# A change to a kernel

A Trainium2 kernel in raw Bass. Each change is traced through the code before it is run; then its result is given, and at the end why.

## The inputs

The reference program's inputs, by name, type and shape:

~~~text
L0_attn_x: float32 [2, 1024, 256]
L0_attn_Wq: float32 [256, 256]
L0_attn_Wk: float32 [256, 256]
L0_attn_Wv: float32 [256, 256]
L0_attn_Wp: float32 [256, 256]
L0_attn_bp: float32 [256]
L0_ffn_W_fc: float32 [1024, 256]
L0_ffn_W_proj: float32 [256, 1024]
L1_attn_wq_a: float32 [192, 256]
L1_attn_q_a_ln_w: float32 [192]
L1_attn_wq_b: float32 [3072, 192]
L1_attn_wkv_a: float32 [128, 256]
L1_attn_kv_a_ln_w: float32 [64]
L1_attn_wkv_b: float32 [4096, 64]
L1_attn_wo: float32 [256, 2048]
L1_ffn_w1: float32 [704, 256]
L1_ffn_w2: float32 [704, 256]
L1_ffn_w3: float32 [256, 704]
~~~

## The kernel

This version passes the check below. Parts that the changes do not touch are left out, as marked.

~~~python
import concourse.bass as bass
from concourse import mybir
from contextlib import ExitStack
F32 = mybir.dt.float32
F32R = mybir.dt.float32r
BF16 = mybir.dt.bfloat16
ALU = mybir.AluOpType
ACT = mybir.ActivationFunctionType
AX = mybir.AxisListType
P = 128
B, T, E = 2, 1024, 256
NT = T // P
KE = E // P
HALF = 512
# ... lines 15 to 22 left out
TOK_B = TOK_G // 2
# ... lines 24 to 29 left out
QL, KL = 192, 64
# ... lines 31 to 43 left out
class Phase:
# ... lines 45 to 48 left out
    def sem(self, name):
        s = self.ctx.enter_context(self.nc.semaphore(f"{self.tag}_{name}"))
        self.sems.append(s)
        return s
    def part(self, tag):
# ... lines 54 to 108 left out
def act_high(e, banks, units, turned, high):
    for u, (srcs, hi, _) in enumerate(units):
        e.wait_ge(turned, u + 1)
        m, n = srcs[0].shape[-1], srcs[0].shape[0] * len(srcs)
        e.activation(hi, banks[u % len(banks)][0:m, 0:n], ACT.Copy).then_inc(high, 1)
def dve_low(e, banks, units, high, low):
    for u, (srcs, hi, lo) in enumerate(units):
# ... lines 116 to 119 left out
        e.tensor_tensor(lo, banks[u % len(banks)][0:m, 0:n], hi[0:m].bitcast(F32), ALU.subtract).then_inc(low, 1)
# ... lines 121 to 155 left out
def weights0(nc, C, W, Wq, Wk, Wv, Wp, Wfc, Wproj):
    with Phase(nc, "w0") as ph:
# ... lines 158 to 198 left out
        with nc.Block() as block:
# ... lines 200 to 214 left out
            def _(e):
                link = chained(e, step)
                def ternary(src, dst, came, made):
# ... lines 218 to 226 left out
                    link(e.tensor_tensor(pos[:, :, :], pos[:, :, :], neg[:, :, :], ALU.subtract))
# ... lines 228 to 237 left out
def layer_norm_engines(ph, C, x, came, xn, xt_h, xt_l, banks):
# ... lines 239 to 247 left out
    def dve(e, link):
# ... lines 249 to 259 left out
        for tt in range(NT):
            e.tensor_scalar(xn[:, tt, :], x[:, tt, :], mv[:, tt, 0:1], rstd[:, tt:tt + 1],
                            ALU.subtract, ALU.mult).then_inc(S["xn_ready"], 1)
# ... lines 263 to 270 left out
def project0(ph, C, W, b, x_in, xt_h, xt_l, x, qk_d, v_d, bias, bp):
# ... lines 272 to 286 left out
    def sync(e):
# ... lines 288 to 291 left out
        for mt in range(4):
# ... lines 293 to 295 left out
            for part, stage in ((0, stage_h), (1, stage_l)):
                e.dma_start(qk_d[part, mt * P:(mt + 1) * P, bass.ds(b * T, T)], stage[:, mt, :].bitcast(F32)).then_inc(stored, 16)
# ... lines 298 to 310 left out
    def project_tensor(e, n):
# ... lines 312 to 317 left out
        if kind == "qk":
            m, t = slice(mt * P, (mt + 1) * P), slice(c * HALF, (c + 1) * HALF)
            ins = accumulate(e, bank[:, :], three_products(
                [(W.qk_h[:, k, m], W.qk_l[:, k, m], xt_h[:, k, t], xt_l[:, k, t]) for k in range(KE)]))
        else:
            for i in range(2):
                t = slice((2 * c + i) * P, (2 * c + i + 1) * P)
# ... lines 325 to 327 left out
    def project_scalar(e, n):
        kind, mt, c = jobs[n]
        e.wait_ge(product, n + 1)
        if kind == "qk":
            e.activation(stage_h[:, mt, c * HALF:(c + 1) * HALF], banks[n % 2][:, :], ACT.Copy,
                         scale=factor(mt)).then_inc(high, 1)
        else:
            e.activation(stage_v[:, c, :], banks[n % 2][:, :], ACT.Copy).then_inc(high, 1)
    def project_vector(e, n):
        kind, mt, c = jobs[n]
        if kind == "qk":
            e.wait_ge(high, n + 1)
            at = slice(c * HALF, (c + 1) * HALF)
            e.scalar_tensor_tensor(out=stage_l[:, mt, at], in0=banks[n % 2][:, :], scalar=factor(mt),
                                   in1=stage_h[:, mt, at].bitcast(F32), op0=ALU.mult,
                                   op1=ALU.subtract).then_inc(low, 1)
# ... lines 344 to 349 left out
def feed0(ph, C, W, before, b, xt_h, xt_l, x, bias, acc_d):
# ... lines 351 to 359 left out
        ph.sem(n) for n in ("up", "relu", "squared", "high", "low", "fourth", "joined"))
    down, sums, root, step, biased, added, out = (
        ph.sem(n) for n in ("down", "sums", "root", "step", "biased", "added", "out"))
# ... lines 363 to 366 left out
    def tensor(e):
        def lift(n):
# ... lines 369 to 371 left out
            t = slice(c * HALF, (c + 1) * HALF)
# ... lines 373 to 375 left out
        def drop(c):
# ... lines 377 to 379 left out
            for i in range(4):
                tt = 4 * c + i
                q = slice(i * P, (i + 1) * P)
# ... lines 383 to 389 left out
                e.matmul(ssq[:, tt:tt + 1], total[:, c, i * P:(i + 1) * P], C.ones[:, 0:1],
                         start=True, stop=True).then_inc(sums, 1)
        for n in range(len(jobs)):
            if n < before.jobs:
                before.project_tensor(e, n)
            lift(n)
            if n == before.jobs:
                drop(0)
        drop(NCH - 1)
    def scalar(e):
        def round_h(n):
            c, m = jobs[n]
            e.wait_ge(squared, n + 1)
            e.activation(h_h[:, c, m, :], h[:, n % RING, :], ACT.Copy).then_inc(high, 1)
            if n >= RING:
                e.wait_ge(joined, n - RING + 1)
            e.activation(sq[:, n % RING, :], h[:, n % RING, :], ACT.Square).then_inc(fourth, 1)
        for n, (c, m) in enumerate(jobs):
            if n < before.jobs:
                before.project_scalar(e, n)
            e.wait_ge(up, n + 1)
            if n >= RING:
                e.wait_ge(squared, n - RING + 1)
            e.activation(r[:, n % RING, :], up_banks[n % 2][:, :], ACT.Relu).then_inc(relu, 1)
            if n >= 2:
                round_h(n - 2)
        for n in range(len(jobs) - 2, len(jobs)):
            round_h(n)
        e.wait_ge(step, 1)
        e.activation(rms[:, :], ms[:, :], ACT.Sqrt).then_inc(root, 1)
    def gpsimd(e):
        for n, (c, m) in enumerate(jobs):
            e.wait_ge(relu, n + 1)
            if n >= RING:
                e.wait_ge(high, n - RING + 1)
                e.wait_ge(low, n - RING + 1)
                e.wait_ge(fourth, n - RING + 1)
            e.tensor_tensor(h[:, n % RING, :], r[:, n % RING, :], r[:, n % RING, :], ALU.mult).then_inc(squared, 1)
    def vector(e):
        for tt in range(NT):
            e.tensor_tensor(x[:, tt, :], x[:, tt, :], bias[:, :], ALU.add).then_inc(biased, 1)
        def join(n):
            c, m = jobs[n]
            e.wait_ge(high, n + 1)
            e.tensor_tensor(h_l[:, c, m, :], h[:, n % RING, :], h_h[:, c, m, :].bitcast(F32),
                            ALU.subtract).then_inc(low, 1)
            e.wait_ge(fourth, n + 1)
            if m == 0:
                e.tensor_copy(total[:, c, :], sq[:, n % RING, :]).then_inc(joined, 1)
            else:
                e.wait_ge(joined, n)
                e.tensor_tensor(total[:, c, :], total[:, c, :], sq[:, n % RING, :], ALU.add).then_inc(joined, 1)
        for n in range(len(jobs) + 2):
            if n < before.jobs:
                before.project_vector(e, n)
            if n >= 2:
                join(n - 2)
        e.wait_ge(sums, NT)
        e.tensor_scalar(ms[:, :], ssq[:, 0:NT], 1.0 / HID0, RMS0_EPS, ALU.mult, ALU.add).then_inc(step, 1)
        e.wait_ge(root, 1)
        e.reciprocal(rms[:, :], rms[:, :]).then_inc(step, 1)
        e.wait_ge(step, 2)
        e.wait_ge(down, NT)
        e.wait_ge(biased, NT)
        for tt in range(NT):
            e.scalar_tensor_tensor(out=x[:, tt, :], in0=down_bank[tt][:, (tt % 2) * E:(tt % 2 + 1) * E],
                                   scalar=rms[:, tt:tt + 1], in1=x[:, tt, :],
                                   op0=ALU.mult, op1=ALU.add).then_inc(added, 1)
    def sync(e):
        acc = acc_d[b].rearrange("(t p) m -> p t m", p=P)
        for n in range(NT // 2):
            t = slice(2 * n, 2 * n + 2)
            e.wait_ge(added, 2 * n + 2)
            e.dma_start(acc[:, t, :], x[:, t, :]).then_inc(out, 16)
        e.wait_ge(out, 16 * (NT // 2))
    return Programs(tensor=tensor, scalar=scalar, gpsimd=gpsimd, vector=vector, sync=sync)
class Core:
    def __init__(self, heads, groups):
        self.heads, self.groups = heads, groups
        self.steps = [(c, hd, 2 * c + i) for c in range(NQC) for hd in range(heads) for i in range(2)]
# ... lines 470 to 476 stand in the diff
    def wide(self, t):
        return sum(self.steps[x % self.SG][2] >= 4 for x in range(t))
    @staticmethod
    def n_units(i):
        return (i + 4) // 4
    def unit0(self, t):
        return t // self.SG * self.UG + sum(self.units[:t % self.SG])
    def iterate(self, e, slot, tail):
        n_it = self.groups // 2
        for t in range(self.SI):
            slot(0, t, False, False)
        for n in range(1, n_it - 1):
            for t in range(self.SI):
                slot(n, t, True, False)
        for t in range(self.SI + tail):
            slot(n_it - 1, t, True, True)
def wait_place(e, core, n, t, later, ot_out):
    tt = t - core.out_lag
    if later and 0 <= tt < core.SI and (tt + 1) % core.per_chunk == 0 and core.steps[tt % core.SG][0] == 0:
        e.wait_ge(ot_out[tt // core.SG], n * 16)
class Soft:
    def __init__(self, ph, core):
        self.core = core
        self.p = ph.sb("p", [P, NPB, T])
        self.pt = ph.sb("pt", [P, 2, core.heads, NT, QC])
        self.nm = ph.sb("nm", [P, NST])
        self.part = ph.sb("part", [P, NST])
        self.halved = ph.sem("halved")
        self.l = ph.sb("l", [P, NST])
        self.rl = ph.sb("rl", [P, NST])
        self.scored = ph.sem("scored")
        self.maxed = ph.sem("maxed")
        self.exped = ph.sem("exped")
        self.recip = ph.sem("recip")
        self.gate = ph.sem("gate")
        self.normed = ph.sem("normed")
        self.turned = ph.sem("turned")
        self.ev_dve = ph.sem("ev_dve")
        self.ev_act = ph.sem("ev_act")
        self.pv = ph.sem("pv")
        self.o_out = ph.sem("o_out")
def softmax_dve(e, C, s, n, t, later):
    core = s.core
    S = n * core.SI + t
    evacuate(e, C, s, n, t, later, 0)
    if t < core.SI:
        c, hd, i = core.steps[t % core.SG]
        e.wait_ge(s.scored, S + 1)
        k = t % NST
        k0, k1 = i // 4 * HALF, (i + 1) * P
        so_far = -MASKED
        if k0:
            so_far = s.part[:, k:k + 1]
            e.tensor_reduce(so_far, C.score[t % 2][:, 0:k0], AX.X, ALU.min).then_inc(s.halved, 1)
            e.wait_ge(s.halved, n * core.wide(core.SI) + core.wide(t + 1))
        tail = C.score[t % 2][:, k0:k1]
        e.tensor_tensor_reduce(out=tail, in0=tail, in1=C.mask_a[:, HALF - (k1 - k0):HALF], scale=1.0,
                               scalar=so_far, op0=ALU.add, op1=ALU.min,
                               accum_out=s.nm[:, k:k + 1]).then_inc(s.maxed, 1)
    if (t >= 1 or later) and t - 1 < core.SI:
        k = (t - 1) % NST
        e.wait_ge(s.exped, S)
        e.reciprocal(s.rl[:, k:k + 1], s.l[:, k:k + 1]).then_inc(s.recip, 1)
def evacuate(e, C, s, n, t, later, parity):
    core = s.core
    tt = t - LAG - (1 - parity)
    if (tt < 0 and not later) or tt >= core.SI:
        return
    c, hd, i = core.steps[tt % core.SG]
    u0 = core.unit0(tt % core.SI) + (0 if tt >= 0 else -2 * core.UG)
    mine = s.ev_act if parity else s.ev_dve
    cc = tt // core.SG * NQC + c
    for w in range(core.n_units(i)):
        if (u0 + w) % 2 != parity:
            continue
        U = n * 2 * core.UG + u0 + w
        e.wait_ge(s.turned, U + 1)
        if later or cc >= 2:
            e.wait_ge(s.pv, n * 2 * NQC + cc - 1)
        k0, k1 = 4 * w, min(4 * w + 4, i + 1)
        dst = s.pt[:, c % 2, hd, k0:k1, (i % 2) * P:(i % 2 + 1) * P]
        src = C.turn[parity][:, 0:(k1 - k0) * P].rearrange("p (k q) -> p k q", q=P)
        if parity:
            e.activation(dst, src, ACT.Copy).then_inc(mine, 1)
# ... lines 561 to 567 left out
        c, hd, i = core.steps[t % core.SG]
# ... lines 569 to 579 left out
    c, hd, i = core.steps[t % core.SG]
# ... lines 581 to 585 left out
def softmax_pe(e, C, s, n, t, later, score, value, width):
# ... lines 587 to 589 left out
        c, hd, i = core.steps[t % core.SG]
# ... lines 591 to 615 left out
    for j in range(core.pieces):
        tt = t - LAG - 2 - j
        if not ((tt >= 0 or later) and tt < core.SI and (tt + 1) % core.per_chunk == 0):
# ... lines 619 to 630 left out
        each = -(-n_k // core.pieces)
# ... lines 632 to 638 left out
def softmax_out(e, C, s, n, t, later, place):
    core = s.core
    tt = t - core.out_lag
    if (tt >= 0 or later) and tt < core.SI and (tt + 1) % core.per_chunk == 0:
# ... lines 643 to 645 left out
        e.activation(place(n, g, c), C.out[(g * NQC + c) % len(C.out)][:, 0:QC], ACT.Copy).then_inc(s.o_out, 1)
# ... lines 647 to 680 left out
        which = extra(at, g, t)
# ... lines 682 to 686 left out
    which = maxima_of(M_TURN, g, t)
# ... lines 688 to 699 left out
def attend0(nc, C, qk_d, v_d, ot_d, m_d):
    with Phase(nc, "a0") as ph:
        RM = 48
        raw = [ph.sb(f"raw_{n}", [P, H0, TOK_B]) for n in "qk"]
# ... lines 704 to 706 left out
        part = ph.sb("part", [P, G0, 4])
# ... lines 708 to 743 left out
        def rows(hd):
            return slice(64 * (hd // 2), 64 * (hd // 2) + 64)
        with nc.Block() as block:
            @block.sync
            def _(e):
                def load(g):
                    wait(e, ordered, 2 * g)
                    for m, parts in ((0, (0, 1, 0)), (1, (0, 0, 1))):
                        for blk in range(2):
                            for rep, part_ in enumerate(parts):
# ... lines 754 to 756 left out
                                e.dma_start(raw[m][r0:r0 + D0, :, :], src[:, :, at:at + TOK_B]).then_inc(landed[m], 16)
# ... lines 758 to 795 left out
            def _(e):
                def reorder(g):
                    wait(e, b_scored, (g - 2) * SLOTS)
                    for m in range(2):
                        e.wait_ge(landed[m], (g + 1) * 96)
                        src = raw[m][:, :, :].rearrange("p j t -> p t j")
# ... lines 802 to 815 left out
                e.memset(raw[0][:, :, :], 0.0).then_inc(cleared, 1)
# ... lines 817 to 833 left out
            def _(e):
                def free_a(*user):
                    r = AT_A[user] - len(a_banks)
                    if r >= 0:
# ... lines 838 to 840 left out
                        elif kind == "turn":
# ... lines 842 to 928 left out
            def _(e):
                def minimum(g, k):
# ... lines 931 to 934 left out
                    if i >= 4 and w == 0:
                        e.tensor_reduce(part[:, hd, i - 4:i - 3], bank[:, 0:n], AX.X, ALU.min).then_inc(a_maxed, 1)
                        return
                    so_far = -MASKED
                    if w:
                        e.wait_ge(a_maxed, g * SLOTS + k - 1)
                        so_far = part[:, hd, i - 4:i - 3]
# ... lines 942 to 944 left out
                def cut(g, c):
# ... lines 946 to 950 left out
                    e.tensor_tensor(m_hl[:, :, 1, :, :], src, m_hl[:, :, 0, :, :].bitcast(F32), ALU.subtract).then_inc(m_cut, 1)
# ... lines 952 to 959 left out
                e.memset(raw[1][:, :, :], -1.0).then_inc(cleared, 1)
# ... lines 961 to 976 left out
            def _(e):
# ... lines 978 to 985 left out
                def maxima_out(g, c):
                    e.wait_ge(m_turned, 2 * g + c + 1)
                    wait(e, m_saved, 16 * (2 * g + c))
                    e.activation(mt[:, :], bank_b("turn", g, c)[0:32, 0:P], ACT.Copy).then_inc(m_out, 1)
                def output(g, c):
                    e.wait_ge(pv, g * KEYS_B + (4, KEYS_B)[c])
                    wait(e, normed, 2 * g + 2 * c - 1)
                    e.activation(oraw[:, c, :], pv_bank[:, :], ACT.Copy).then_inc(o_out, 1)
# ... lines 994 to 1006 left out
def output0(ph, C, w_p, b, ot_d, acc_d, before):
# ... lines 1008 to 1016 left out
    def load(e):
        heads = ot_d[b * NG:(b + 1) * NG].rearrange("g p t -> p g t")
        for n in range(NT // 2):
            t = slice(2 * n * P, (2 * n + 2) * P)
# ... lines 1021 to 1029 left out
        for sem, value in before:
# ... lines 1031 to 1044 left out
def weights1(ph, C, W, wq_a, wkv_a, w1, w2, w3):
# ... lines 1046 to 1049 left out
    part = ph.sb("part", [P, 3])
# ... lines 1051 to 1084 left out
    def tensor(e):
        for m in range(3):
            e.wait_ge(parts, m + 1)
            e.matmul(C.banks[7][:, m:m + 1], C.ones[:, :], part[:, m:m + 1], start=True, stop=True).then_inc(totals, 1)
    def vector(e):
        link = chained(e, step)
        flat = [m[:, :, :].rearrange("p a c -> p (a c)") for m in mats]
        for m in range(3):
            e.wait_ge(came[m], 32 if m < 2 else 16)
            e.tensor_reduce(part[:, m:m + 1], flat[m], AX.X, ALU.add, apply_absolute_value=True).then_inc(parts, 1)
# ... lines 1095 to 1097 left out
        for m in range(3):
            link(e.tensor_scalar(neg[:, :], flat[m], -1.0, limit[:, m:m + 1], ALU.mult, ALU.is_gt))
            link(e.tensor_scalar(flat[m], flat[m], limit[:, m:m + 1], None, ALU.is_gt))
            link(e.tensor_tensor(flat[m], flat[m], neg[:, :], ALU.subtract))
# ... lines 1102 to 1118 left out
def fuse1(ph, C, W, before, q_ln, wq_b, wkv_b, wo, wf_d):
# ... lines 1120 to 1135 left out
    half = QL - P
    sizes = (P, half)
    turn_banks = C.banks[4:8]
    def load(e):
        e.dma_start(ln[:, 0:1], q_ln[0:P].rearrange("(p a) -> p a", a=1)).then_inc(came, 16)
        e.dma_start(ln[0:half, 1:2], q_ln[P:QL].rearrange("(p a) -> p a", a=1)).then_inc(came, 16)
        heads = wq_b.rearrange("(h r) l -> r h l", r=QHEAD)
        e.dma_start(nope[:, :, :], heads[0:NOPE, :, :]).then_inc(came, 16)
        for n, (hd, odd) in enumerate(((1, 0), (1, 1), (0, 0), (0, 1))):
# ... lines 1145 to 1150 left out
    def sync(e):
        for g in range(NG1):
# ... lines 1153 to 1155 left out
            for part in range(2):
                e.dma_start(wf_d[g][half * part:half * (part + 1), 2, :], wf[0:half, g % 2, 1, part, :]).then_inc(stored[g % 2], 16)
# ... lines 1158 to 1160 left out
        for sem, value in before.psum_free:
# ... lines 1162 to 1182 left out
    def vector(e):
        e.wait_ge(came, 16 * 9)
        for g in range(NG1):
# ... lines 1186 to 1191 left out
            for k, m in enumerate(sizes):
                e.wait_ge(high, 2 * g + k + 1)
                e.tensor_tensor(wf[0:m, g % 2, k, 1, :], f[0:m, g % 2, k, :], wf[0:m, g % 2, k, 0, :].bitcast(F32),
                                ALU.subtract).then_inc(low, 1)
    def scalar(e):
        for g in range(NG1):
            if g >= 2:
                e.wait_ge(stored[g % 2], 48 * (g // 2))
            for k, m in enumerate(sizes):
                e.wait_ge(scaled, 2 * g + k + 1)
                e.activation(wf[0:m, g % 2, k, 0, :], f[0:m, g % 2, k, :], ACT.Copy).then_inc(high, 1)
        act_high(e, turn_banks, units, turned, moved)
        for g in range(NG1):
            e.wait_ge(outp, g + 1)
            e.activation(W.wof[:, g, :], C.banks[2 + g % 2][:, 0:E], ACT.Copy).then_inc(kept, 1)
    return Programs(sync=load), Programs(sync=sync, tensor=tensor, vector=vector, scalar=scalar)
def project1(ph, C, W, b, acc_d, cos, sin, kv_ln, x, xt_h, xt_l, ql_h, ql_l, keys, v):
# ... lines 1209 to 1223 left out
    half = QL - P
    vs = ph.sb("vs", [P, NT, KL])
    units = [([qn[:, tt, k * P:(k + 1) * P] for tt in range(4 * c, 4 * c + 4)],
              ql_h[:, k, c * HALF:(c + 1) * HALF], ql_l[0:m, k, c * HALF:(c + 1) * HALF])
             for k, m in ((0, P), (1, half)) for c in range(NCH)]
# ... lines 1229 to 1238 left out
    def tensor(e):
        pe_ln(e)
        e.wait_ge(xt_ready, n_xt)
        for tt in range(NT):
            if tt >= 4:
                e.wait_ge(lat_out, tt - 3)
            t = slice(tt * P, (tt + 1) * P)
            accumulate(e, banks[tt % 4][:, 0:LAT], three_products(
                [(xt_h[:, k, t], xt_l[:, k, t], W.lat_h[:, k, :], W.lat_l[:, k, :]) for k in range(KE)])).then_inc(product, 1)
    def scalar(e):
        act_ln(e)
        for tt in range(NT):
            e.wait_ge(product, tt + 1)
            e.activation(lat[:, tt, :], banks[tt % 4][:, 0:LAT], ACT.Copy).then_inc(lat_out, 1)
# ... lines 1253 to 1265 left out
    def gpsimd(e):
        link = chained(e, pool_step)
        link(e.memset(ql_l[half:P, 1, :].bitcast(F32), 0.0))
# ... lines 1269 to 1274 left out
        for k, at in ((kk[0], KL), (kk[1], 0)):
            link(e.tensor_tensor(k[:, :, at:at + R], rot[:, 0, :, :], rot[:, 1, :, :], ALU.subtract))
# ... lines 1277 to 1294 left out
        for sem, value in before.psum_free:
# ... lines 1296 to 1302 left out
def feed1(ph, C, W, before, b, xt_h, xt_l, x, acc_d):
# ... lines 1304 to 1308 left out
        ph.sem(n) for n in ("up", "gated", "hidden", "high", "low", "down", "added", "out"))
# ... lines 1310 to 1312 left out
    def tensor(e):
        for sem, value in before.psum_free:
            e.wait_ge(sem, value)
        def lift(n):
            c, m = jobs[n]
            if n >= 2:
                e.wait_ge(hidden, n - 1)
            t = slice(c * HALF, (c + 1) * HALF)
            for j in range(2):
                w = [W.w12[:, k, (j * HT1 + m) * P:(j * HT1 + m + 1) * P] for k in range(KE)]
                ins = accumulate(e, up_banks[n % 2][j][:, :],
                                 [(w[k], xt[:, k, t]) for k in range(KE) for xt in (xt_h, xt_l)])
            ins.then_inc(up, 1)
        def drop(c):
            e.wait_ge(high, (c + 1) * HT1)
            e.wait_ge(low, (c + 1) * HT1)
            for i in range(4):
                tt = 4 * c + i
                q = slice(i * P, (i + 1) * P)
                accumulate(e, down_bank[tt][:, (tt % 2) * E:(tt % 2 + 1) * E],
                           [(hh[:, m, q], W.w3[:, m, :]) for m in range(HT1) for hh in (h_h, h_l)]).then_inc(down, 1)
        for n in range(len(jobs)):
            lift(n)
            if n >= HT1 and n % HT1 == 1:
                drop(n // HT1 - 1)
        drop(NCH - 1)
    def scalar(e):
        def round_h(n):
            c, m = jobs[n]
            e.wait_ge(hidden, n + 1)
            if c:
                e.wait_ge(down, 4)
            e.activation(h_h[:, m, :], h[:, n % RING, :], ACT.Copy).then_inc(high, 1)
        for n in range(len(jobs)):
            e.wait_ge(up, n + 1)
            if n >= RING:
                e.wait_ge(hidden, n - RING + 1)
            e.activation(gate[:, n % RING, :], up_banks[n % 2][0][:, :], ACT.Sigmoid).then_inc(gated, 1)
            if n >= 1:
                round_h(n - 1)
        round_h(len(jobs) - 1)
    def vector(e):
        def rest_h(n):
            c, m = jobs[n]
            e.wait_ge(high, n + 1)
            if c:
                e.wait_ge(down, 4)
            e.tensor_tensor(h_l[:, m, :], h[:, n % RING, :], h_h[:, m, :].bitcast(F32), ALU.subtract).then_inc(low, 1)
        for n in range(len(jobs)):
            e.wait_ge(gated, n + 1)
            if n >= RING:
                e.wait_ge(high, n - RING + 1)
                e.wait_ge(low, n - RING + 1)
            e.tensor_tensor(h[:, n % RING, :], up_banks[n % 2][1][:, :], gate[:, n % RING, :], ALU.mult).then_inc(hidden, 1)
            if n >= 1:
                rest_h(n - 1)
        rest_h(len(jobs) - 1)
        for tt in range(NT):
            e.wait_ge(down, tt + 1 if tt % 2 else tt + 2)
            e.tensor_tensor(x[:, tt, :], down_bank[tt][:, (tt % 2) * E:(tt % 2 + 1) * E], x[:, tt, :],
                            ALU.add).then_inc(added, 1)
    def sync(e):
        acc = acc_d[b].rearrange("(t p) m -> p t m", p=P)
        for n in range(NT // 2):
            t = slice(2 * n, 2 * n + 2)
            e.wait_ge(added, 2 * n + 2)
            e.dma_start(acc[:, t, :], x[:, t, :]).then_inc(out, 16)
        e.wait_ge(out, 16 * (NT // 2))
    made = Programs(tensor=tensor, scalar=scalar, vector=vector, sync=sync)
    made.psum_free = [(added, NT)]
    return made
PREP = 16
def attend1(nc, C, b, wf_d, rows_cos, rows_sin, ql_h, ql_l, keys, v, ot_d):
    core = Core(G1, NG1)
    assert core.SG == PREP
    with Phase(nc, "a1") as ph:
        s = Soft(ph, core)
        q = [[[ph.sb(f"q{u}{hd}{part}", [P, T], F32R) for part in "hl"] for hd in range(2)] for u in range(2)]
        wf = [ph.sb(f"wf{u}", [P, 3, 2 * P], F32R) for u in range(2)]
        raw, swap = ph.sb("raw", [P, T]), ph.sb("swap", [P, T])
        ct, st = ph.sb("ct", [P, T]), ph.sb("st", [P, T])
        ot = ph.sb("ot", [P, 2, T])
        tables = ph.sem("tables")
# ... lines 1396 to 1402 stand in the diff
        PE_ROWS = (slice(64, 128), slice(0, 64))
        LAT_ROWS = (slice(0, 64), slice(64, 128))
        def place(g, k):
            return C.banks[k % 4] if isinstance(g, int) and g == 0 else C.prep
        def prep_pe(e, g, u, k, later):
# ... lines 1408 to 1421 stand in the diff
            accumulate(e, place(g, k)[:, :], [
                (wf[u][:, a, m], x[:, kt, t])
                for a, kt, x in ((0, 0, ql_h), (0, 0, ql_l), (1, 0, ql_h), (2, 1, ql_h), (2, 1, ql_l))]).then_inc(lifted, 1)
        def wf_count(g, u):
            return (g - u) * 8 + 16
        def prep_act(e, g, u, k, later):
# ... lines 1428 to 1435 stand in the diff
                e.wait_ge(lifted, g * 4 + k + 1)
                t = slice((k - 2) * HALF, (k - 1) * HALF)
                for hd in range(2):
# ... lines 1439 to 1477 stand in the diff
            g = t // PREP
            return n * 2 + g + 1, (g + 1) % 2, at[t % PREP]
        with nc.Block() as block:
            @block.sync
            def _(e):
                def load(g, u, later):
                    if later:
# ... lines 1485 to 1494 stand in the diff
                load(0, 0, 0)
                e.dma_start(ct[:, :], rows_cos).then_inc(tables, 16)
                e.dma_start(st[:, :], rows_sin).then_inc(tables, 16)
                exchange(0)
                load(1, 1, 0)
                exchange(1)
                for n in range(1, NG1 // 2):
                    load(n * 2, 0, 1)
                    exchange(n * 2)
                    load(n * 2 + 1, 1, 1)
                    store(n * 2 - 2, 0)
                    exchange(n * 2 + 1)
                    store(n * 2 - 1, 1)
                for u in range(2):
                    store(NG1 - 2 + u, u)
                for u in range(2):
                    e.wait_ge(ot_out[u], 16 * (NG1 // 2))
            @block.tensor
            def _(e):
                def score(g, hd, i, k0, k1):
                    qh, ql = q[g][hd]
                    kh, kl = keys[hd]
                    a = slice(i * P, (i + 1) * P)
                    return [(qh[:, a], kh[:, k0:k1]), (ql[:, a], kh[:, k0:k1]), (qh[:, a], kl[:, k0:k1])]
                def value(g, hd, k):
                    return v[:, k, :]
# ... lines 1521 to 1528 stand in the diff
                        prep_pe(e, *nxt, True)
                for k in range(4):
                    prep_pe(e, 0, 0, k, False)
                core.iterate(e, slot, core.out_lag + 1)
            @block.vector
            def _(e):
                def slot(n, t, later, last):
                    softmax_dve(e, C, s, n, t, later)
                    nxt = next_pair(n, t, last, AT_DVE)
                    if nxt:
                        prep_dve(e, *nxt)
                for k in (2, 3):
                    prep_dve(e, 0, 0, k)
                e.wait_ge(tables, 32)
                for k in range(6):
                    rotate(e, 0, k)
                for k in (4, 5):
                    prep_dve(e, 0, 0, k)
                core.iterate(e, slot, core.out_lag + 1)
            @block.scalar
            def _(e):
                def place(n, g, c):
                    return ot[:, g % 2, c * QC:(c + 1) * QC]
                def slot(n, t, later, last):
                    wait_place(e, core, n, t, later, ot_out)
                    softmax_out(e, C, s, n, t, later, place)
                    softmax_act(e, C, s, n, t, later)
                    nxt = next_pair(n, t, last, AT_ACT)
                    if nxt:
                        prep_act(e, *nxt, True)
                for k in range(6):
                    prep_act(e, 0, 0, k, False)
                core.iterate(e, slot, core.out_lag + 1)
            @block.gpsimd
            def _(e):
                def slot(n, t, later, last):
                    if t < core.SI:
                        softmax_pool(e, s, n, t)
                    nxt = next_pair(n, t, last, AT_POOL)
                    if nxt:
                        g, _, k = nxt
                        rotate(e, g, k)
                e.wait_ge(tables, 32)
                core.iterate(e, slot, 0)
def output1(nc, C, W, b, ot_d, acc_d, out_d):
    with Phase(nc, "o1") as ph:
        x = ph.sb("x", [P, NT, E])
        ot = ph.sb("ot", [P, NG1, T])
        came = [ph.sem(f"came{i}") for i in range(NT)]
        product, added, out = (ph.sem(n) for n in ("product", "added", "out"))
        with nc.Block() as block:
            @block.sync
            def _(e):
                def pair(a, n):
                    return a[:, 2 * n:2 * n + 2, :]
                acc = acc_d[b].rearrange("(t p) m -> p t m", p=P)
                heads = ot_d[bass.ds(b * NG1, NG1)].rearrange("g p t -> p g t")
                for tt in range(NT):
                    t = slice(tt * P, (tt + 1) * P)
                    e.dma_start(ot[:, :, t], heads[:, :, t]).then_inc(came[tt], 16)
                    if tt % 2 == 0:
                        e.dma_start(pair(x, tt // 2), pair(acc, tt // 2)).then_inc(came[tt], 16)
                for n in range(NT // 2):
                    e.wait_ge(added, 2 * n + 2)
                    e.dma_start(pair(out_d[b].rearrange("(t p) m -> p t m", p=P), n), pair(x, n)).then_inc(out, 16)
                e.wait_ge(out, 16 * (NT // 2))
            @block.tensor
            def _(e):
                for tt in range(NT):
                    e.wait_ge(came[tt], 16 if tt % 2 else 32)
                    accumulate(e, C.banks[tt][:, 0:E],
                               [(ot[:, g, tt * P:(tt + 1) * P], W.wof[:, g, :]) for g in range(NG1)]).then_inc(product, 1)
            @block.vector
            def _(e):
                for tt in range(NT):
                    if tt % 2 == 0:
                        e.wait_ge(came[tt], 32)
                    e.wait_ge(product, tt + 1)
                    e.tensor_tensor(x[:, tt, :], C.banks[tt][:, 0:E], x[:, tt, :], ALU.add).then_inc(added, 1)
class Named:
    pass
def program(nc, x, Wq, Wk, Wv, Wp, bp, Wfc, Wproj, wq_a, q_ln, wq_b, wkv_a, kv_ln, wkv_b, wo, w1, w2, w3,
# ... lines 1611 to 1619 left out
    with ExitStack() as ctx:
# ... lines 1621 to 1633 left out
        with ExitStack() as layer:
# ... lines 1635 to 1638 left out
            with ExitStack() as dense:
# ... lines 1640 to 1649 left out
                with nc.Fori(0, B) as b:
                    with Phase(nc, "d0") as ph:
                        p = project0(ph.part("p0"), C, W, b, x_in, xt_h, xt_l, xb, qk_d, v_d, bias, bp)
                        run(nc, p, feed0(ph.part("f0"), C, W, p, b, xt_h, xt_l, xb, bias, acc_d))
# ... lines 1654 to 1659 left out
            with Phase(nc, "ww") as ph:
                w = weights1(ph.part("w1"), C, W, wq_a, wkv_a, w1, w2, w3)
                outputs = [output0(ph.part(f"o0b{b}"), C, w_p, b, ot_d, acc_d, w.psum_free) for b in range(B)]
                turn = w.turn([free for _, rest in outputs for free in rest.psum_free])
                load, fuse = fuse1(ph.part("fu"), C, W, turn, q_ln, wq_b, wkv_b, wo, wf_d)
                run(nc, w, outputs[0][0], outputs[1][0], load, outputs[0][1], outputs[1][1], turn, fuse)
            with nc.Fori(0, B) as b:
                with ExitStack() as batch:
# ... lines 1668 to 1670 left out
                    keys = [[bsb(f"k{i}{part}", [P, T], F32R) for part in "hl"] for i in range(2)]
                    v = bsb("v", [P, NT, KL])
                    with ExitStack() as dense:
# ... lines 1674 to 1677 left out
                        with Phase(nc, "d1") as ph:
                            p = project1(ph.part("p1"), C, W, b, acc_d, cos, sin, kv_ln, xb, xt_h, xt_l, ql_h, ql_l, keys, v)
                            f = feed1(ph.part("f1"), C, W, p, b, xt_h, xt_l, xb, acc_d)
                            run(nc, p, f, turn1(ph.part("t1"), C, p, f))
# ... lines 1682 to 1706 left out
~~~

## The check

Each version is built for the chip and then run in the instruction-level simulator with its race detector on. The run must end, and the outputs must be finite and agree with the reference within bounds. A version can fail by a data race, a semaphore race, a deadlock, NaN or inf, wrong values, a read of memory that it has not written, or a refusal by the build. The simulator fills memory that was never written with NaN and refuses most reads of bytes that still belong to an earlier tile.

## Change 1, to the kernel above

~~~diff
--- before.py
+++ after.py
@@ -470,7 +470,7 @@
         self.SG = len(self.steps)
         self.SI = 2 * self.SG
         self.per_chunk = 2 * heads
-        self.pieces = self.per_chunk - 1
+        self.pieces = 1
         self.out_lag = LAG + 2 + self.pieces
         self.units = [self.n_units(i) for _, _, i in self.steps]
         self.UG = sum(self.units)
@@ -1396,7 +1396,7 @@
         wf_in, ot_out = [ph.sem("wf_in0"), ph.sem("wf_in1")], [ph.sem("ot_out0"), ph.sem("ot_out1")]
         lifted = ph.sem("lifted")
         raw_out = ph.sem("raw_out")
-        swapped = ph.sem("swapped")
+        swapped = [ph.sem("swapped0"), ph.sem("swapped1")]
         roped = ph.sem("roped")
         qhi = ph.sem("qhi")
         qlo = ph.sem("qlo")
@@ -1408,14 +1408,14 @@
             if k == 0:
                 e.wait_ge(wf_in[u], wf_count(g, u))
                 if later:
-                    e.wait_ge(qlo, g * 6)
+                    e.wait_ge(qlo, g * 8)
             elif not later:
                 pass
             elif k <= 2:
                 e.wait_ge(raw_out, g * 2 + k)
             else:
-                e.wait_ge(qhi, g * 6 + 2)
-                e.wait_ge(qlo, g * 6 + 2)
+                e.wait_ge(qhi, g * 8 + 2)
+                e.wait_ge(qlo, g * 8 + 2)
             c = k % 2
             m = slice(P, 2 * P) if k < 2 else slice(0, P)
             t = slice(c * HALF, (c + 1) * HALF)
@@ -1428,8 +1428,8 @@
             if k < 2:
                 e.wait_ge(lifted, g * 4 + k + 1)
                 if later and k == 0:
-                    e.wait_ge(qhi, g * 6)
-                    e.wait_ge(qlo, g * 6)
+                    e.wait_ge(qhi, g * 8)
+                    e.wait_ge(qlo, g * 8)
                 t = slice(k * HALF, (k + 1) * HALF)
                 e.activation(raw[:, t], place(g, k)[:, :], ACT.Copy).then_inc(raw_out, 1)
             elif k < 4:
@@ -1439,39 +1439,40 @@
                     r = LAT_ROWS[hd]
                     e.activation(q[u][hd][0][r, t], place(g, k)[r, :], ACT.Copy).then_inc(qhi, 1)
             else:
-                hd = k - 4
-                r = PE_ROWS[hd]
-                e.wait_ge(roped, g * 6 + 6)
-                e.activation(q[u][hd][0][r, :], raw[r, :], ACT.Copy).then_inc(qhi, 1)
+                half = k - 4
+                t = slice(half * HALF, (half + 1) * HALF)
+                e.wait_ge(roped, g * 6 + 3 * half + 3)
+                for hd in range(2):
+                    r = PE_ROWS[hd]
+                    e.activation(q[u][hd][0][r, t], raw[r, t], ACT.Copy).then_inc(qhi, 1)
         def prep_dve(e, g, u, k):
-            if k < 4:
-                e.wait_ge(qhi, g * 6 + 2 * (k - 1))
-                t = slice((k - 2) * HALF, (k - 1) * HALF)
-                for hd in range(2):
+            e.wait_ge(qhi, g * 8 + 2 * (k - 1))
+            half = k % 2
+            t = slice(half * HALF, (half + 1) * HALF)
+            for hd in range(2):
+                if k < 4:
                     r = LAT_ROWS[hd]
-                    e.tensor_tensor(q[u][hd][1][r, t], place(g, k)[r, :], q[u][hd][0][r, t].bitcast(F32),
-                                    ALU.subtract).then_inc(qlo, 1)
-            else:
-                hd = k - 4
-                r = PE_ROWS[hd]
-                e.wait_ge(qhi, g * 6 + 5 + hd)
-                e.tensor_tensor(q[u][hd][1][r, :], raw[r, :], q[u][hd][0][r, :].bitcast(F32),
-                                ALU.subtract).then_inc(qlo, 1)
+                    whole = place(g, k)[r, :]
+                else:
+                    r = PE_ROWS[hd]
+                    whole = raw[r, t]
+                e.tensor_tensor(q[u][hd][1][r, t], whole, q[u][hd][0][r, t].bitcast(F32), ALU.subtract).then_inc(qlo, 1)
         def rotate(e, g, k):
-            t = slice((k % 2) * HALF, (k % 2 + 1) * HALF)
-            if k < 2:
-                e.wait_ge(swapped, (g + 1) * 64)
+            half, part = k // 3, k % 3
+            t = slice(half * HALF, (half + 1) * HALF)
+            if part == 0:
+                e.wait_ge(swapped[half], (g + 1) * 64)
                 e.tensor_tensor(swap[:, t], swap[:, t], st[:, t], ALU.mult).then_inc(roped, 1)
-            elif k < 4:
-                e.wait_ge(raw_out, g * 2 + 2)
+            elif part == 1:
+                e.wait_ge(raw_out, g * 2 + half + 1)
                 e.tensor_tensor(raw[:, t], raw[:, t], ct[:, t], ALU.mult).then_inc(roped, 1)
             else:
                 e.wait_ge(roped, g * 6 + k)
                 e.tensor_tensor(raw[:, t], raw[:, t], swap[:, t], ALU.add).then_inc(roped, 1)
-        AT_PE = {0: 0, 2: 1, 4: 2, 6: 3}
-        AT_ACT = {0: 0, 2: 1, 4: 2, 6: 3, 12: 4, 13: 5}
-        AT_DVE = {5: 2, 7: 3, 13: 4, 14: 5}
-        AT_POOL = {4: 0, 5: 1, 6: 2, 7: 3, 8: 4, 9: 5}
+        AT_PE = {0: 0, 1: 1, 3: 2, 5: 3}
+        AT_ACT = {0: 0, 1: 1, 3: 2, 5: 3, 6: 4, 9: 5}
+        AT_DVE = {4: 2, 6: 3, 7: 4, 10: 5}
+        AT_POOL = {2: 0, 3: 1, 4: 2, 5: 3, 6: 4, 7: 5}
         def next_pair(n, t, last, at):
             if t >= core.SI or t % PREP not in at or (last and t >= PREP):
                 return None
@@ -1485,10 +1486,12 @@
                         e.wait_ge(lifted, (g - 1) * 4)
                     e.dma_start(wf[u][:, :, :].bitcast(F32), wf_d[g]).then_inc(wf_in[u], 16)
                 def exchange(g):
-                    e.wait_ge(raw_out, (g + 1) * 2)
-                    for r in range(0, P, 64):
-                        e.dma_start(swap[r:r + 32, :], raw[r + 32:r + 64, :]).then_inc(swapped, 16)
-                        e.dma_start(swap[r + 32:r + 64, :], raw[r:r + 32, :]).then_inc(swapped, 16)
+                    for half in range(2):
+                        t = slice(half * HALF, (half + 1) * HALF)
+                        e.wait_ge(raw_out, 2 * g + half + 1)
+                        for r in range(0, P, 64):
+                            e.dma_start(swap[r:r + 32, t], raw[r + 32:r + 64, t]).then_inc(swapped[half], 16)
+                            e.dma_start(swap[r + 32:r + 64, t], raw[r:r + 32, t]).then_inc(swapped[half], 16)
                 def store(g, u):
                     e.wait_ge(s.o_out, (g + 1) * NQC)
                     e.dma_start(ot_d[b * NG1 + g], ot[:, u, :]).then_inc(ot_out[u], 16)
@@ -1521,8 +1524,8 @@
                 def slot(n, t, later, last):
                     if t < core.SI and t % PREP == 0:
                         g = t // PREP
-                        e.wait_ge(qhi, (n * 2 + g + 1) * 6)
-                        e.wait_ge(qlo, (n * 2 + g + 1) * 6)
+                        e.wait_ge(qhi, (n * 2 + g + 1) * 8)
+                        e.wait_ge(qlo, (n * 2 + g + 1) * 8)
                     softmax_pe(e, C, s, n, t, later, score, value, KL)
                     nxt = next_pair(n, t, last, AT_PE)
                     if nxt:
~~~

### Trace

**Step 1: the hunks, in order.**
- `self.pieces = 1`: `Core`; alters `out_lag` to LAG+3 and the `j` loop of `softmax_pe`, the `tail` of `iterate`.
- `swapped` becomes two semaphores, one per half of T.
- `prep_pe`: thresholds on `qhi`/`qlo` go from 6 to 8 per group; bank `C.prep`.
- `prep_act`: thresholds become 8; k = 4, 5 now handle a half of T for both heads (`raw` to `q` hi), waiting on `roped` g*6+3*half+3.
- `prep_dve`: one formula for k = 2..5; `q` lo, two increments each.
- `rotate`: order by half, then swap*st, raw*ct, add.
- `AT_PE/ACT/DVE/POOL`: new slots.
- `exchange`: four DMAs per half, on `raw` and `swap`.
- Tensor slot: group gate becomes multiples of 8.

**Step 2: do increments match the 8 per group?** `prep_act` k=2..5 each loop over two heads with `.then_inc(qhi, 1)`, so `qhi` passes 8g+2, 4, 6, 8. `prep_dve` waits for 8g+2(k-1): k=2 gives 2, k=3 gives 4, k=4 gives 6, k=5 gives 8, each after both heads. `qlo` also gets two per k, total 8. The tensor gate `(n*2+g+1)*8` at n=0, g=0 is 8, which is group 0 complete; at n=1, g=1 it is 32, groups 0 to 3. `prep_pe` k=0 with `g*8` means groups 0..g-1. Consistent.

**Step 3: bank `C.prep` for later groups.** PE k=0 follows `qlo` 8g, which follows every hi and lo read of the former group. PE k=1 waits `raw_out` 2g+1, k=2 waits 2g+2, k=3 waits `qhi` and `qlo` at 8g+2. ACT reads wait `lifted` 4g+k+1. DVE reads k=2 only after ACT's two reads (8g+2), and k=3 after 8g+4. No two engines hold the bank together. Group 0 uses `banks[0..3]` and its readers finish before the gate of 8.

**Step 4: could raw*ct overwrite `raw` while the exchange DMAs read it?** `rotate` k=1 waits only `raw_out` 2g+1 itself, which is issued before the DMAs. But k=0 on the same engine waited `swapped[0]` at (g+1)*64, four DMAs of 16 in that half. So all DMA reads of raw half 0 have landed. k=3 waits `swapped[1]` and k=4 then writes raw half 1. DVE (g=0) and Pool (g≥1) both keep this order. The hazard is closed by `e.wait_ge(swapped[half], (g + 1) * 64)`.

**Step 5: can one half's completions fill the other's count?** With one semaphore they could; with two, `swapped[0]` receives exactly 64 per group. Group g+1's DMAs wait `raw_out` 2g+3, and ACT makes that only after `qlo` 8(g+1), which follows rotation g. The Trainium skill's DMA page says only the full count means landed; every wait is for a full multiple.

**Step 6: rotation arithmetic and `roped`.** Order 0,1,2,3,4,5. k=2 waits 6g+2: swap*st and raw*ct of half 0 done. k=5 waits 6g+5: all of half 1's products done. ACT k=4 waits 6g+3, k=5 waits 6g+6. While ACT and DVE read raw half 0, Pool works on columns 512:1024; disjoint. Could 6g+3 be met by k=3 before k=2 finishes? Both are on one engine, whose queue the skill's PSUM page calls strict FIFO, and k=3 comes after k=2 in it. DVE makes group 0's six and Pool the rest; Pool's first waits `swapped[0]` ≥ 128, behind ACT's `raw_out` 3, which follows ACT's `roped` ≥ 6. The increments are ordered.

**Step 7: reuse of `raw`, `swap` and `q[u]`.** ACT k=0 of group G writes `raw` after `qhi` and `qlo` reach 8G, covering ACT and DVE reads; k=1 follows on the same engine. The new DMAs write `swap` after `raw_out`, hence after the old adds. ACT k=2 writes `q[u]`, last read by group G-2's scores; it waits `lifted` 4G+3, a matmul issued in group G-1's slot 3, after those scores, and matmuls complete in program order. k=4 comes later still, and DVE follows through `qhi`.

**Step 8: does a new slot placement close a cycle?** Chain for G in a group's slots:
- PE slot 0 lifts k=0; ACT slot 0 copies; PE slot 1 waits for it; ACT slot 1; PE slot 3 waits `raw_out` from ACT slot 1.
- ACT slot 3 makes `qhi` 2; DVE slot 4 makes `qlo` 2; PE slot 5 (k=3) waits for these; ACT slot 5; DVE slot 6.
- Pool slot 2 needs `swapped[0]`, from ACT slot 0; Pool slot 5 needs `swapped[1]`, from ACT slot 1.
- Pool slot 4 gives `roped` 3, needed by ACT slot 6. DVE's reciprocal for step 4 comes in DVE slot 5, which precedes its slot-7 k=4 and needs ACT's exponential of step 4. Pool slot 7 needs DVE slot 8 at most; ACT uses it in slot 9, DVE in slot 10.

Each printed wait points backward. The bodies of `softmax_act` and `softmax_pool`, with `gate`, are left out; the margin of two slots cannot be checked against them entirely.

**Step 9: the sync queue.** For n=1 it runs load(2), exchange(2), load(3), store(0), exchange(3), store(1). exchange(2) needs `raw_out` 5 and 6, ACT at n=0, t=16 and 17. store(0) needs `o_out` 4, at t=15+out_lag, now earlier by two. exchange(3) needs ACT at n=1, t=0 and 1. store(1) needs `o_out` 8, at n=1, t=out_lag-1, before exchange(4) at t=16. `wait_place` for chunk tt=3 needs store(0), which lies ahead of exchange(3). No circle.

**Step 10: prologue.** PE lifts 0..3 without `later` waits. ACT makes `raw_out` 1, 2, then `qhi` 2, 4, then waits `roped` 3. DVE does k=2,3, tables, six rotations, then k=4,5. The rotations need only exchange(0) and `raw_out`. It runs through.

**Step 11: one piece.** PE issues the whole chunk at tt=t-LAG-2. DVE evacuates that step in slot tt+LAG+1, one slot earlier; ACT in tt+LAG, two earlier. ACT's output at tt=t-LAG-3 comes one slot after PE's. Evacuating chunk cc starts at slot 4cc+LAG and needs `pv` of chunk cc-2, issued at 4cc-3+LAG. Tail: last PE work is t=33+LAG, last output t=34+LAG, inside 32+out_lag+1 = 36+LAG slots (t up to 35+LAG). `each` becomes n_k. The waits inside lines 619 to 638 are left out.

**Step 12: legality.** The lo subtraction for k≥4 takes `raw[r, t]` and `q[...][r, t]`, both starting at the same partition; for k<4 only one input is PSUM. The DMA slices cover 32 partitions and 512 contiguous columns. Every `swap` and `raw` element is written before its half is used: rows r:r+32 and r+32:r+64 for r=0 and 64 cover all 128.

**Step 13: weighing.** No fault was found. The riskiest new access is the in-place raw*ct beside per-half exchange DMAs, closed by the `swapped[half]` wait just ahead on the same engine. The remaining doubt is in unprinted softmax lines with one piece and the tighter slots. A pass is expected.

Verdict before the run: it passes the check (chance of passing: 87 in 100).

### Result

The version passed the check. It also gave the right result on a Trainium2 chip.

## Why change 1 passed

A near version failed with a semaphore race:

~~~text
SemaphoreRace: DVE (I-9983) waits for semaphore $108 a1_swapped >= 64, which can be met by SP (I-7583) (incremented it to 16), SP (I-7584) (incremented it to 32), SP (I-7585) (incremented it to 48), SP (I-7586) (incremented it to 64) and also by SP (I-7588) (incremented it to 80), SP (I-7589) (incremented it to 96), SP (I-7590) (incremented it to 112), SP (I-7591) (incremented it to 128): on hardware the wait may pass after either.
~~~

From that version to this one:

~~~diff
--- before.py
+++ after.py
@@ -1397,5 +1397,5 @@
         lifted = ph.sem("lifted")
         raw_out = ph.sem("raw_out")
-        swapped = ph.sem("swapped")
+        swapped = [ph.sem("swapped0"), ph.sem("swapped1")]
         roped = ph.sem("roped")
         qhi = ph.sem("qhi")
@@ -1462,5 +1462,5 @@
             t = slice(half * HALF, (half + 1) * HALF)
             if part == 0:
-                e.wait_ge(swapped, (2 * g + half + 1) * 64)
+                e.wait_ge(swapped[half], (g + 1) * 64)
                 e.tensor_tensor(swap[:, t], swap[:, t], st[:, t], ALU.mult).then_inc(roped, 1)
             elif part == 1:
@@ -1491,6 +1491,6 @@
                         e.wait_ge(raw_out, 2 * g + half + 1)
                         for r in range(0, P, 64):
-                            e.dma_start(swap[r:r + 32, t], raw[r + 32:r + 64, t]).then_inc(swapped, 16)
-                            e.dma_start(swap[r + 32:r + 64, t], raw[r:r + 32, t]).then_inc(swapped, 16)
+                            e.dma_start(swap[r:r + 32, t], raw[r + 32:r + 64, t]).then_inc(swapped[half], 16)
+                            e.dma_start(swap[r + 32:r + 64, t], raw[r:r + 32, t]).then_inc(swapped[half], 16)
                 def store(g, u):
                     e.wait_ge(s.o_out, (g + 1) * NQC)
~~~

The place most likely to break is the split exchange. Two batches of four DMAs, one per half, can be in flight together, because `exchange` waits only for `raw_out` between them and never for its own first batch.

In the near version both batches raise one `swapped`. DVE's wait for half 0 is `swapped` >= 64. The message lists four SP increments to 64, then four more to 128, that can meet it. These are evidently half 0's and half 1's DMAs. The Trainium skill's DMA page gives the rule: each DMA adds its 16 from up to sixteen engines that finish independently, so two in flight on one semaphore can fill each other's count. DVE could then multiply `swap[:, t]`, and next overwrite `raw[:, t]`, before half 0 has landed or been read.

Here `.then_inc(swapped[half], 16)` with `e.wait_ge(swapped[half], (g + 1) * 64)` gives each half four DMAs, exactly 64 per group. The next group's batch is held back by `raw_out`, which ACT raises only after `qhi` and `qlo` reach 8 per finished group, hence after that group's rotations. So only the intended DMAs can meet each wait. This version passed the simulator and gave the right result on a chip.

The trace in hindsight. The forecast was right. Steps 4 and 5 decided it: step 5 asks whether one half's completions can fill the other's count and closes it with the two semaphores, the near version's exact fault.

Step 10, "The rotations need only exchange(0) and `raw_out`", is incomplete: `rotate` k=2 also waits `roped` 2 and k=5 waits `roped` 5. DVE itself supplies both, so nothing changes.

The other recounted figures hold: `qhi` and `qlo` 8 per group, gate 32, `swapped[0]` 128 for group 1, `out_lag` down by two, tail to 35+LAG. Steps 8 and 11 left doubts on unprinted softmax lines. The passing runs settle that the tighter slots neither deadlock nor race under the checker, and that the single piece gives correct values.

To carry over. Check too that the next round's increments are ordered after this round's wait, or after the increments which that wait counts.
